# A change to a kernel

A Trainium2 kernel in raw Bass. Each change is traced through the code before it is run; then its result is given, and at the end why.

## The inputs

The reference program's inputs, by name, type and shape:

~~~text
x: float32 [128, 128, 128]
adj: float32 [128, 128, 128]
L0_gnn_W: float32 [128, 128]
L0_gnn_b: float32 [128]
L0_ffn_Wr: float32 [128, 8]
L0_ffn_br: float32 [8]
L0_ffn_ln_g: float32 [8, 128]
L0_ffn_ln_b: float32 [8, 128]
L0_ffn_W1: float32 [8, 128, 512]
L0_ffn_b1: float32 [8, 512]
L0_ffn_W2: float32 [8, 512, 128]
L0_ffn_b2: float32 [8, 128]
~~~

## The kernel

This version passes the check below. Parts that the changes do not touch are left out, as marked.

~~~python
# ... lines 1 to 8 stand in the diff
P = 128
EPS = 1e-5
TINY = 1.2e-38
WSCALE = 64.0
GPU = 4
# ... lines 14 to 21 stand in the diff
    if not isinstance(count, int) or count > 0:
        eng.wait_ge(sem, count)
class Time:
    def __init__(self, ring, i, k, active):
        self.ring, self.i, self.k, self.active = ring, i, k, active
    def unit(self, stage):
        m, r = self.i + (self.k - stage) // self.ring, (self.k - stage) % self.ring
        return self.ring * m + r, m, r
def steps(eng, ring, units, last_stage, step, start_round=None):
    def one(i, k, active):
        if k == 0 and start_round:
            start_round(i)
        step(Time(ring, i, k, active))
    def peeled(t):
        one(t // ring, t % ring, [0 <= t - s < units for s in range(last_stage + 1)])
    for t in range(2 * ring):
        peeled(t)
    with eng.Fori(2, units // ring) as i:
        for k in range(ring):
# ... lines 41 to 56 stand in the diff
    B, N, D = x.shape
    E, _, H = w1.shape
    HJ = H // P
    TOKENS = B * N
# ... lines 61 to 78 stand in the diff
    rows_u = rows[0:TOKENS, :].rearrange("(u c n) f -> u n c f", c=GPU, n=P)
    rows_c = rows[0:TOKENS, :].rearrange("(c n) f -> n c f", n=P)
    out_rows = out.rearrange("b n d -> (b n) d")
    with ExitStack() as ctx:
        def sb(name, shape, dt=F32, where=ctx):
# ... lines 84 to 90 stand in the diff
        iota_e = sb("iota_e", [P, B, E], BF16)
        ident_h = sb("ident_h", [P, P], F16)
# ... lines 93 to 96 left out
        gnn_w_in = sb("gnn_w_in", [P, P])
        gnn_v = sb("gnn_v", [P, P])
# ... lines 99 to 126 stand in the diff
            pair_rows = sb("pair_rows", [P, RING_A, GPU, 2 * D], where=a)
            adjT = sb("adjT", [P, 3, UW], where=a)
# ... lines 129 to 160 left out
        tiles_end = sb("tiles_end", [P, PAIRS])
# ... lines 162 to 166 left out
        based = onehot[:, :, :].rearrange("p q c -> p (q c)")[:, 0:ROUNDS * LISTS].rearrange(
            "p (n s) -> p n s", n=ROUNDS)
# ... lines 169 to 192 stand in the diff
        small_ld = sem("small_ld")
        w1_ld, w2_ld = ([sem(f"{n}_ld{half}") for half in range(2)] for n in ("w1", "w2"))
# ... lines 195 to 201 stand in the diff
         xnT_ok, lg_ps, lg_ok) = (sem("a_" + n) for n in (
# ... lines 203 to 224 stand in the diff
                eng.wait_ge(rows_st[r], 16 * ((UNITS - r + RING_A - 1) // RING_A))
        @block.sync
        def _(sp):
            def step(t):
# ... lines 229 to 252 left out
            sp.wait_ge(consts, CONSTS)
            sp.dma_start(rows[TOKENS:TOKENS + 1, :], zero_row[:, :]).then_inc(pad_st, 16)
            sp.wait_ge(wab_ok, 1)
            sp.dma_start(rows_c[:, :, 2 * D:2 * D + 2], wab[:, :, :]).then_inc(wab_st, 16)
            sp.wait_ge(pad_st, 16)
# ... lines 258 to 264 stand in the diff
            pool.memset(ident[:, :], 0.0).then_inc(ident_ok, 1)
# ... lines 266 to 271 stand in the diff
            pool.wait_ge(pool_ok, 2)
            def step(t):
# ... lines 274 to 290 left out
            def const(ins):
                ins.then_inc(consts, 1)
# ... lines 293 to 295 left out
            const(pool.affine_select(out=before[:, :], in_=before[:, :], compare_op=ALU.is_gt, fill=0.0,
                                     base=0, pattern=[[1, P]], channel_multiplier=-1))
            const(pool.memset(keep[:, :, 0], 0.0))
            const(pool.memset(ones_b[:, :], 1.0))
            for ap, pattern, base, per_row in ((iota_q, [[1, PAIRS], [0, B]], 0, 0),
# ... lines 301 to 319 stand in the diff
                made[0] += 1
                ins.then_inc(pool_link, 1)
                pool.wait_ge(pool_link, made[0])
            s = {n: t[:, :] for n, t in sm.items()}
            pool.wait_ge(share_ok, 1)
            then(pool.tensor_tensor(s["w2"], s["e"], s["w1"], ALU.mult))
            pool.tensor_tensor(s["t1"], s["first"], s["w1"], ALU.mult)
            then(pool.tensor_tensor(s["t2"], s["first"], s["w2"], ALU.mult))
# ... lines 328 to 330 left out
            pool.tensor_tensor(wab[:, :, 1], s["w1"], s["t2"], ALU.add).then_inc(wab_ok, 1)
            pool.wait_ge(list_ok, 1)
# ... lines 333 to 371 stand in the diff
                act.dma_start(dst, src).then_inc(loaded, 16)
            small(gnn_w_in[:, :], gnn_w, gnn_ld)
# ... lines 374 to 395 stand in the diff
                    ge(act, xs_ok, u + 1)
                    ge(act, agg_ps, u - 1)
                    for c in range(GPU):
                        last = act.activation(xd[:, r % 2, c], x_in[:, r, c], ACT.Identity,
                                              bias=nms[:, r % 2, c:c + 1], scale=xs[:, r % 2, c:c + 1])
# ... lines 401 to 414 left out
                if t.active[2]:
# ... lines 416 to 418 left out
                    act.activation(aggT[:, r % 2], bank[2][:, :], ACT.Copy).then_inc(agg_ok, 1)
                if t.active[STAT2 + 1]:
                    u, m, r = t.unit(STAT2 + 1)
# ... lines 422 to 428 stand in the diff
                if t.active[7]:
                    u, m, r = t.unit(7)
                    ge(act, xnT_ps, u + 1)
# ... lines 432 to 452 stand in the diff
                    if c % DVE_STEP != DVE_STEP - 1:
                        if c >= 8 or not isinstance(n, int):
                            act.wait_ge(acc_ps, WB * n + (c - 7))
                        act.activation(hi_step[:, c % 8], iota_hi[:, :], ACT.Sign,
                                       bias=sm["step_bias"][:, bass.ds(WB * n + c, 1)]).then_inc(step_ok, 1)
# ... lines 458 to 509 stand in the diff
                if t.active[0]:
                    u, m, r = t.unit(0)
# ... lines 512 to 543 left out
                if t.active[7]:
# ... lines 545 to 548 left out
                    for c in range(GPU):
                        last = pe.transpose(bank[6][:, c * P:(c + 1) * P], pair_rows[:, r, c, 0:D], ident[:, :])
                    last.then_inc(xnT_ps, 1)
# ... lines 552 to 562 stand in the diff
                      stop=True).then_inc(prefix_ps, 1)
            pe.wait_ge(rank_ok, 1)
# ... lines 565 to 567 left out
            with pe.Fori(0, ROUNDS // 2) as n2:
                for half in range(2):
                    n = 2 * n2 + half
                    pe.wait_ge(acc_used, n + 1)
                    for c in range(WB):
                        pe.wait_ge(hot_ok, WB * n + (c + 1))
                        if c % DVE_STEP != DVE_STEP - 1:
                            pe.wait_ge(step_ok, ACT_STEPS * n + (c - c // DVE_STEP + 1))
# ... lines 576 to 639 stand in the diff
            dve.tensor_reduce(gnn_u[:, 0:1], gnn_w_in[:, :], AX.X, ALU.add).then_inc(gnn_sum, 1)
            dve.wait_ge(gnn_sum, 1)
            dve.tensor_scalar(gnn_u[:, 1:2], gnn_b_col[:, :], gnn_u[:, 0:1], 1.0 / D, ALU.subtract,
                              ALU.mult).then_inc(gnn_sum, 1)
            def step(t):
# ... lines 645 to 700 left out
                if t.active[1]:
# ... lines 702 to 704 left out
                    dve.scalar_tensor_tensor(nms[:, r1 % 2], mr[:, r1 % 2], 1.0, dinv[:, r1], ALU.add,
                                             ALU.mult).then_inc(xs_ok, 1)
                if t.active[STAT2 + 1]:
                    ge(dve, rt_ok, u5 + 1)
                    dve.tensor_tensor(ratio[:, r5], rt[:, r5 % 2], y[:, par, 2 * GPU:3 * GPU],
# ... lines 710 to 716 stand in the diff
                if t.active[8]:
                    u8, _, r8 = t.unit(8)
# ... lines 719 to 725 left out
            def then(ins):
                made[0] += 1
                ins.then_inc(link, 1)
                dve.wait_ge(link, made[0])
# ... lines 730 to 752 left out
            then(dve.tensor_scalar(s["b"], s["b"], float(E - 1), None, ALU.add))
            then(dve.tensor_scalar(s["t3"], s["a"], -0.5, E - 1.5, ALU.mult, ALU.add))
# ... lines 755 to 765 stand in the diff
                                   q_h[:, :].unsqueeze(1).to_broadcast([P, PAIRS, B]), ALU.is_equal))
            flat = "p q c -> p (q c)"
# ... lines 768 to 784 left out
            then(dve.tensor_reduce(s["slot"], slots[:, :, :].rearrange("p q c -> p c q"), AX.X, ALU.add))
            dve.wait_ge(rank_ps, 1)
            then(dve.tensor_tensor(s["slot"], s["slot"], bank[5][:, 0:B], ALU.add))
            then(dve.tensor_copy(slot_i[:, :], s["slot"]))
# ... lines 789 to 814 left out
            hot(ROUNDS - 1)
            keep_sums(ROUNDS - 2, 0)
# ... lines 817 to 827 stand in the diff
                dve.tensor_scalar(tb[:, :], tb[:, :], 1.0, None, ALU.add).then_inc(tiles_ok, 1)
            for some in (slice(0, FIRST), slice(FIRST, LISTS)):
# ... lines 830 to 839 left out
                                       ALU.mult))
                dve.scalar_tensor_tensor(list_i[:, some], list_f[:, some], -1.0, list_t[:, some], ALU.add,
# ... lines 842 to 881 stand in the diff
    import concourse.bacc as bacc
# ... lines 883 to 893 left out
~~~

## The check

Each version is built for the chip and then run in the instruction-level simulator with its race detector on. The run must end, and the outputs must be finite and agree with the reference within bounds. A version can fail by a data race, a semaphore race, a deadlock, NaN or inf, wrong values, a read of memory that it has not written, or a refusal by the build. The simulator fills memory that was never written with NaN and refuses most reads of bytes that still belong to an earlier tile. The race detector takes semaphore waits and drains, with what follows from them, as order. Queue order serves between TensorE's matmuls and transposes, except in the row-tile case below; on another engine it does not order a compute instruction's write after an earlier compute instruction's read, whatever the distance. It also counts as data races, when nothing orders them, two engines on one PSUM bank and 32-partition quadrant, reads included; two matmuls from different row tiles of one tiling mode into one bank and quadrant; and two Pool instructions in which different Q7 cores both read or both write the same 16 partitions, the cores being counted from each operand's start partition. A wait on an engine's compute instruction covers its earlier compute instructions. Most reads of SBUF or PSUM bytes last written under another tensor's name are refused, padding included.

## Change 1, to the kernel above

~~~diff
--- before.py
+++ after.py
@@ -1,8 +1,9 @@
+import itertools
 from contextlib import ExitStack
 import concourse.bass as bass
 from concourse import mybir
 F32, F16, BF16 = mybir.dt.float32, mybir.dt.float16, mybir.dt.bfloat16
-I32, U32 = mybir.dt.int32, mybir.dt.uint32
+I32, U32, U8 = mybir.dt.int32, mybir.dt.uint32, mybir.dt.uint8
 ALU = mybir.AluOpType
 ACT = mybir.ActivationFunctionType
 AX = mybir.AxisListType
@@ -14,8 +15,10 @@
 DVE_STEP = 5
 ACT_XN = 2
 WB = 16
-RING_A, RING_B = 6, 6
-W1_STAGE, W2_STAGE = 3, 4
+RING_A, RING_B = 6, 8
+AHEAD = 6
+HINTS, HINT_EVERY = 6, 8
+WEIGHTS_AT = 0
 def ge(eng, sem, count, most=None):
     if isinstance(count, int) and most is not None:
         count = min(count, most)
@@ -41,16 +44,29 @@
             one(i, k, [True] * (last_stage + 1))
     for t in range(units // ring * ring, units + last_stage):
         peeled(t)
-class Offsets:
-    def __init__(self, eng, name, table, most):
-        self.eng, self.table, self.most = eng, table, most
-        self.regs = [eng.alloc_register(f"{name}_offset{n}") for n in range(2 * (RING_B + 1))]
-    def load(self, i):
-        at = self.table[:, :, :].rearrange("o t n -> o (t n)")
-        self.eng.load(self.regs, at[0:1, bass.ds(2 * RING_B * i, 2 * (RING_B + 1))])
-        self.values = [self.eng.snap(reg, min_val=0, max_val=self.most) for reg in self.regs]
-    def of(self, t, stage, n):
-        return self.values[2 * (t.k - stage + W2_STAGE) + n]
+class Weights:
+    def __init__(self, eng, table, tensor, stride, order):
+        self.eng, self.table, self.stride = eng, table, stride
+        self.bytes = tensor[:, :, :].rearrange("p e n -> p (e n)").bitcast(U8)
+        self.regs = [eng.alloc_register(f"expert{n}") for n in range(4)]
+        self.at, self.order, self.count = {}, order, 0
+    def load(self, u):
+        if u not in self.at:
+            flat = self.table[:, :, :].rearrange("o t n -> o (t n)")
+            self.eng.load(self.regs, flat[0:1, 2 * u:2 * u + 4])
+            for k, reg in enumerate(self.regs):
+                self.at.setdefault(u + k // 2, []).append(self.eng.snap(
+                    reg, min_val=0, max_val=7 * self.stride, guaranteed_mod_val=0, out_of_modulus=256))
+    def ahead(self):
+        for u, n, place in itertools.islice(self.order, HINTS):
+            self.load(u)
+            self.eng.to_reg(self.at[u][n] + (WEIGHTS_AT + 2 * place))
+    def of(self, u, n, place):
+        return self.bytes[:, bass.ds(self.at[u][n] + 2 * place, 2 * P)].bitcast(F16)
+    def used(self):
+        self.count += 1
+        if self.count % HINT_EVERY == 0:
+            self.ahead()
 def pick(ap, u):
     return ap[bass.ds(u, 1)].rearrange("o n c d -> (o n) c d")
 def gnn_moe(nc, x, adj, gnn_w, gnn_b, wr, br, ln_g, ln_b, w1, b1, w2, b2, out):
@@ -61,18 +77,17 @@
     UNITS = B // GPU
     UW = GPU * P
     PAIRS = E * (E - 1) // 2
-    SUBS = 2
-    TW = SUBS * P
-    TILES = (TOKENS + PAIRS * (TW - 1)) // TW
-    LISTS = TILES * SUBS
+    TW = P
+    LISTS = (TOKENS + PAIRS * (TW - 1)) // TW
     ROW = 2 * D + 2
     PAD_ROW = TOKENS
     ROUNDS = B // WB
-    FIRST = 2 * SUBS * RING_B
+    FIRST = 2 * RING_B
     ACT_STEPS = WB - WB // DVE_STEP
     LW = 104
-    BIAS = 2 * HJ
-    assert N == P and D == P and B == P and H % TW == 0
+    W1H, W1L, W2H, W2L, B2 = 0, H, 2 * H, 3 * H, 4 * H
+    WPE = 4 * H + D
+    assert N == P and D == P and B == P and H % TW == 0 and P < LISTS <= 2 * P
     rows = nc.dram_tensor("token_rows", [TOKENS + 1, ROW], F32).ap()
     x_u = x.rearrange("(u c) n d -> u n c d", c=GPU)
     adj_u = adj.rearrange("(u c) n m -> u n c m", c=GPU)
@@ -84,7 +99,12 @@
             return where.enter_context(nc.sbuf_tensor(name, shape, dt))
         def sem(name):
             return ctx.enter_context(nc.semaphore(name))
+        wts = sb("wts", [P, E, WPE], F16)
         ident = sb("ident", [P, P])
+        lean = sb("lean", [P, P])
+        mix = sb("mix", [P, E, P])
+        last_row = sb("last_row", [1, P])
+        ones_2 = sb("ones_2", [P, P], F16)
         before = sb("before", [P, P], BF16)
         ones_b = sb("ones_b", [P, P], BF16)
         neg_half = sb("neg_half", [P, 4 * GPU])
@@ -99,28 +119,26 @@
         gnn_b_col = sb("gnn_b_col", [P, 1])
         gnn_u = sb("gnn_u", [P, 2])
         gnn_v_in = sb("gnn_v_in", [P, P])
+        wr_in = sb("wr_in", [P, E])
         wr_sb = sb("wr_sb", [P, LW])
         br_all = sb("br_all", [P, E])
         ln_in = sb("ln_in", [2 * E, P])
         lnT = sb("lnT", [P, 2 * E])
-        b1_in = sb("b1_in", [E * HJ, P])
-        b2_in = sb("b2_in", [E, D])
-        biases = sb("biases", [P, E, BIAS])
+        b2_in = sb("b2_in", [64, E, D])
+        b2_h = sb("b2_h", [64, E, D], F16)
         w1_f = sb("w1_f", [P, E, H])
         w2_f = sb("w2_f", [P, E, H])
         w_s = sb("w_s", [P, E, H])
-        w1_s = sb("w1_s", [P, E, 2, H], F16)
-        w2_s = sb("w2_s", [P, E, 2, H], F16)
+        b1_in = w_s[0:1, :, :].rearrange("p e h -> p (e h)")
         gelu_first = sb("gelu_first", [1, 1])
         zero_row = sb("zero_row", [1, ROW])
         iota_q = sb("iota_q", [P, PAIRS, B], F16)
         keep = sb("keep", [P, PAIRS, B], F16)
-        iota_t = sb("iota_t", [P, 1])
+        iota_t = sb("iota_t", [P, 2])
         a_ends = sb("a_ends", [P, E - 1])
         logits = sb("logits", [P, B, E])
         list_i = sb("list_i", [P, LISTS], I32)
-        pe_at = sb("pe_at", [1, TILES + 3 * RING_B, 2], I32)
-        act_at = sb("act_at", [1, TILES + 3 * RING_B, 2], I32)
+        pe_at = sb("pe_at", [1, LISTS + 1, 2], I32)
         with ExitStack() as a:
             x_in = sb("x_in", [P, RING_A, GPU, P], where=a)
             adj_in = sb("adj_in", [P, RING_A, GPU, P], where=a)
@@ -169,24 +187,21 @@
         found = by_round[:, ROUNDS * (LISTS + 1):ROUNDS * (2 * LISTS + 1)].rearrange("p (n s) -> p n s", n=ROUNDS)
         list_f = sb("list_f", [P, LISTS])
         list_t = sb("list_t", [P, LISTS])
-        after = sb("after", [P, PAIRS])
-        q_of = sb("q_of", [P, 1])
-        ta = sb("ta", [P, 1])
-        tb = sb("tb", [P, 1])
+        after = sb("after", [P, 2, PAIRS])
+        q_of = sb("q_of", [P, 2])
+        ta = sb("ta", [P, 2])
+        tb = sb("tb", [P, 2])
         with ExitStack() as early:
             rank = sb("rank", [P, PAIRS, B], F16, where=early)
-        tile_row = sb("tile_row", [P, RING_B, SUBS, ROW])
-        get_idx = sb("get_idx", [P, RING_B, SUBS], I32)
-        put_idx = sb("put_idx", [P, RING_B, SUBS], I32)
-        xh = sb("xh", [P, 2, TW], F16)
-        xl = sb("xl", [P, 2, TW], F16)
-        hid = sb("hid", [P, 2, HJ, TW])
-        hid_h = sb("hid_h", [P, 2, 2, HJ, TW], F16)
-        hid_l = sb("hid_l", [P, 2, 2, HJ, TW], F16)
-        yT = sb("yT", [P, 2, 2, TW])
-        part = sb("part", [P, 2, SUBS, D])
-        result = sb("result", [P, RING_B, SUBS, D])
-        bank = [ctx.enter_context(nc.psum_tensor(f"bank{n}", [P, 512], F32)) for n in range(8)]
+        tile_row = sb("tile_row", [P, RING_B, ROW])
+        xh = sb("xh", [P, 3, P], F16)
+        xl = sb("xl", [P, 3, P], F16)
+        hid_h = sb("hid_h", [P, 3, 2, HJ, P], F16)
+        hid_l = sb("hid_l", [P, 3, 2, HJ, P], F16)
+        part = sb("part", [P, 2, D])
+        result = sb("result", [P, RING_B, D])
+        banks = ctx.enter_context(nc.psum_tensor("banks", [P, 8, 512], F32))
+        bank = [banks[:, n, :] for n in range(8)]
         x_ld = [sem(f"x_ld{r}") for r in range(RING_A)]
         adj_ld = [sem(f"adj_ld{r}") for r in range(RING_A)]
         rows_st = [sem(f"rows_st{r}") for r in range(RING_A)]
@@ -195,7 +210,7 @@
         pad_st, wab_st = sem("pad_st"), sem("wab_st")
         filled, consts = sem("filled"), sem("consts")
         wr_zero, gnn_ld, gnn_sum = sem("wr_zero"), sem("gnn_ld"), sem("gnn_sum")
-        ident_ok, pool_ok = sem("ident_ok"), sem("pool_ok")
+        ident_ok, pool_ok, lean_ok = sem("ident_ok"), sem("pool_ok"), sem("lean_ok")
         prep_ps, prep_ok = sem("prep_ps"), sem("prep_ok")
         (stats_ok, mv_ok, ve_ok, z_ok, y_ok, dinv_ok, xs_ok, xd_ok, adjT_ps, adjT_ok, agg_ps,
          agg_ok, gnn_ps, relu_ok, x1_ok, nm2_ok, xn_ok, xn_act_ok, rt_ok, ratio_ok, xnT_ps,
@@ -203,22 +218,22 @@
              "stats", "mv", "ve", "z", "y", "dinv", "xs", "xd", "adjT_ps", "adjT", "agg_ps", "agg",
              "gnn_ps", "relu", "x1", "nm2", "xn", "xn_act", "rt", "ratio", "xnT_ps", "xnT",
              "lg_ps", "lg"))
-        link, pool_link, gap_ok, exp_ok, share_ok, wab_ok, count_ok, prefix_ps, tiles_ok, tiles_ps, bias_ok, rank_ok, rank_ps = (
+        link, pool_link, gap_ok, exp_ok, share_ok, wab_ok, count_ok, prefix_ps, tiles_ok, tiles_ps, rank_ok, rank_ps = (
             sem("r_" + n) for n in ("link", "pool_link", "gap", "exp", "share", "wab", "count", "prefix_ps",
-                                    "tiles", "tiles_ps", "bias", "rank", "rank_ps"))
-        slot_ok, hot_ok, step_ok, acc_ps, acc_used, list_ok, table_ok, shift_ps = (sem("r_" + n) for n in (
-            "slot", "hot", "step", "acc_ps", "acc_used", "list", "table", "shift_ps"))
+                                    "tiles", "tiles_ps", "rank", "rank_ps"))
+        slot_ok, hot_ok, step_ok, acc_ps, acc_used, list_ok, table_ok = (sem("r_" + n) for n in (
+            "slot", "hot", "step", "acc_ps", "acc_used", "list", "table"))
         scaled_ok, high_ok, low_ok = sem("w_scaled"), sem("w_high"), sem("w_low")
+        mix_ps, mix_ok, b2_ok = sem("w_mix_ps"), sem("w_mix"), sem("w_b2")
         row_ld = [sem(f"row_ld{r}") for r in range(RING_B)]
         out_st = [sem(f"out_st{r}") for r in range(RING_B)]
-        (get_idx_ok, put_idx_ok, xT_ps, xh_ok, xl_ok, z_ps, hid_ok, hh_ok, hl_ok, y_ps, yT_ok, back_ps,
-         part_ok, res_ok) = (sem("b_" + n) for n in (
-             "get_idx", "put_idx", "xT_ps", "xh", "xl", "z_ps", "hid", "hh", "hl", "y_ps", "yT",
-             "back_ps", "part", "res"))
+        (xT_ps, xh_ok, xl_ok, z_ps, hh_ok, hid_ok, hl_ok, y_ps, part_ok, res_ok) = (sem("b_" + n) for n in (
+            "xT_ps", "xh", "xl", "z_ps", "hh", "hid", "hl", "y_ps", "part", "res"))
         STAT2 = 5
         STEPS_A = UNITS + STAT2
-        SMALL = 6
-        CONSTS = 13
+        SMALL = 7
+        LEAN = 9
+        CONSTS = 12
         block = ctx.enter_context(nc.Block())
         def rows_left(eng):
             for r in range(RING_A):
@@ -258,7 +273,7 @@
             sp.wait_ge(wab_st, 16)
             rows_left(sp)
             for r in range(RING_B):
-                sp.wait_ge(out_st[r], 16 * SUBS * ((TILES - r + RING_B - 1) // RING_B))
+                sp.wait_ge(out_st[r], 16 * ((LISTS - r + RING_B - 1) // RING_B))
         @block.gpsimd
         def _(pool):
             pool.memset(wr_sb[:, :], 0.0).then_inc(wr_zero, 1)
@@ -266,6 +281,17 @@
             pool.wait_ge(ident_ok, 1)
             pool.affine_select(out=ident[:, :], in_=ident[:, :], compare_op=ALU.not_equal, fill=1.0, base=0,
                                pattern=[[-1, P]], channel_multiplier=1).then_inc(ident_ok, 1)
+            pool.affine_select(out=lean[:, :], in_=ident[:, :], compare_op=ALU.not_equal, fill=-1.0, base=1 - P,
+                               pattern=[[0, P]], channel_multiplier=1).then_inc(lean_ok, 1)
+            pool.memset(last_row[:, :], 0.0).then_inc(lean_ok, 1)
+            pool.memset(ones_2[:, :], 0.0).then_inc(lean_ok, 1)
+            pool.memset(wts[:, :, B2:WPE], 0.0).then_inc(lean_ok, 1)
+            pool.wait_ge(lean_ok, 4)
+            pool.memset(lean[:, P - 1:P], 0.0).then_inc(lean_ok, 1)
+            pool.memset(last_row[:, P - 1:P], WSCALE).then_inc(lean_ok, 1)
+            pool.memset(ones_2[0:1, :], 1.0).then_inc(lean_ok, 1)
+            pool.memset(ones_2[32:33, :], 1.0).then_inc(lean_ok, 1)
+            pool.memset(pair_rows[:, :, :, D - 1:D], 1.0).then_inc(lean_ok, 1)
             pool.memset(neg_half[:, :], -0.5).then_inc(pool_ok, 1)
             pool.iota(iota_e[...], pattern=[[0, B], [1, E]], base=-E, channel_multiplier=0,
                       allow_small_or_imprecise_dtypes=True).then_inc(pool_ok, 1)
@@ -301,19 +327,19 @@
                                                (iota_lo, [[1, P]], 0, 0), (iota_hi, [[1, LISTS + 1]], -1, 0),
                                                (number, [[P, WB]], 1, 1),
                                                (round_base, [[WB * P, ROUNDS]], 0, 0),
-                                               (iota_t, [[1, 1]], 0, 1)):
+                                               (iota_t, [[P, 2]], 0, 1)):
                 const(pool.iota(ap[...], pattern=pattern, base=base, channel_multiplier=per_row,
                                 allow_small_or_imprecise_dtypes=True))
             const(pool.memset(zero_row[:, :], 0.0))
             const(pool.memset(pe_at[:, :, :], 0))
-            const(pool.memset(act_at[:, :, :], 0))
             for a in range(E - 1):
                 end = sum(E - 1 - n for n in range(a + 1))
                 last = pool.memset(a_ends[:, a:a + 1], float(end))
             const(last)
-            for n, split in enumerate((w1_s, w2_s)):
-                pool.wait_ge(high_ok, n + 1)
-                pool.tensor_tensor(split[:, :, 1, :], w_s[:, :, :], split[:, :, 0, :],
+            for n, (high, low) in enumerate(((W1H, W1L), (W2H, W2L))):
+                ge(pool, scaled_ok, E)
+                ge(pool, high_ok, n)
+                pool.tensor_tensor(wts[:, :, low:low + H], w_s[:, :, :], wts[:, :, high:high + H],
                                    ALU.subtract).then_inc(low_ok, 1)
             made = [0]
             def then(ins):
@@ -333,39 +359,28 @@
             pool.wait_ge(wab_st, 16)
             pool.wait_ge(pad_st, 16)
             rows_left(pool)
-            last_row, last_token = pool.to_reg(TOKENS), pool.to_reg(TOKENS - 1)
-            def step_b(t):
-                if t.active[1]:
-                    u1, _, r1 = t.unit(1)
-                    ge(pool, get_idx_ok, u1 + 1)
-                    ge(pool, res_ok, u1 - RING_B + 1)
-                if t.active[0]:
-                    u, m, r = t.unit(0)
-                    ge(pool, row_ld[r], 16 * SUBS * m)
-                    pool.tensor_copy(get_idx[:, r, :], list_i[:, bass.ds(SUBS * u, SUBS)]).then_inc(get_idx_ok, 1)
-                if t.active[1]:
-                    for sub in range(SUBS):
-                        pool.indirect_dma_start(
-                            tile_row[:, r1, sub, :], None, rows[:, :],
-                            bass.IndirectOffsetOnAxis(ap=get_idx[:, r1, sub:sub + 1].bitcast(U32), axis=0),
-                            bounds_check=last_row, oob_is_err=False).then_inc(row_ld[r1], 16)
-                pool.wait_ge(list_ok, 1 if isinstance(t.i, int) and (t.i, t.k) < (1, RING_B - 1) else 2)
-                if t.active[6]:
-                    u6, _, r6 = t.unit(6)
-                    ge(pool, res_ok, u6 + 1)
-                    ge(pool, put_idx_ok, u6 + 1)
-                if t.active[5]:
-                    u, m, r = t.unit(5)
-                    ge(pool, out_st[r], 16 * SUBS * m)
-                    pool.tensor_copy(put_idx[:, r, :], list_i[:, bass.ds(SUBS * u, SUBS)]).then_inc(put_idx_ok, 1)
-                if t.active[6]:
-                    for sub in range(SUBS):
-                        pool.indirect_dma_start(
-                            out_rows,
-                            bass.IndirectOffsetOnAxis(ap=put_idx[:, r6, sub:sub + 1].bitcast(U32), axis=0),
-                            result[:, r6, sub, :], None,
-                            bounds_check=last_token, oob_is_err=False).then_inc(out_st[r6], 16)
-            steps(pool, RING_B, TILES, 6, step_b)
+            last_row_at, last_token = pool.to_reg(TOKENS), pool.to_reg(TOKENS - 1)
+            def gather(u):
+                r, m = u % RING_B, u // RING_B
+                ge(pool, res_ok, u - RING_B + 1)
+                pool.indirect_dma_start(
+                    tile_row[:, r, :], None, rows[:, :],
+                    bass.IndirectOffsetOnAxis(ap=list_i[:, u:u + 1].bitcast(U32), axis=0),
+                    bounds_check=last_row_at, oob_is_err=False).then_inc(row_ld[r], 16)
+            def scatter(u):
+                r, m = u % RING_B, u // RING_B
+                pool.wait_ge(res_ok, u + 1)
+                pool.indirect_dma_start(
+                    out_rows, bass.IndirectOffsetOnAxis(ap=list_i[:, u:u + 1].bitcast(U32), axis=0),
+                    result[:, r, :], None,
+                    bounds_check=last_token, oob_is_err=False).then_inc(out_st[r], 16)
+            for u in range(AHEAD):
+                gather(u)
+            pool.wait_ge(list_ok, 2)
+            for u in range(LISTS):
+                if u + AHEAD < LISTS:
+                    gather(u + AHEAD)
+                scatter(u)
         @block.scalar
         def _(act):
             def small(dst, src, loaded):
@@ -374,22 +389,30 @@
             small(gnn_b_col[:, :], gnn_b.rearrange("(d a) -> d a", a=1), gnn_ld)
             small(ln_in[0:E, :], ln_g, small_ld)
             small(ln_in[E:2 * E, :], ln_b, small_ld)
-            small(b1_in[:, :], b1.rearrange("e (j p) -> (e j) p", p=P), small_ld)
-            small(b2_in[:, :], b2, small_ld)
+            small(b1_in, b1.rearrange("(o e) h -> o (e h)", o=1), small_ld)
+            small(b2_in[0:1], b2.rearrange("(o e) d -> o e d", o=1), small_ld)
+            small(b2_in[32:33], b2.rearrange("(o e) d -> o e d", o=1), small_ld)
             small(br_all[:, :], br.partition_broadcast(P), small_ld)
-            act.wait_ge(wr_zero, 1)
-            small(wr_sb[:, 0:E], wr, small_ld)
+            small(wr_in[:, :], wr, small_ld)
             act.wait_ge(gnn_sum, 2)
             act.activation(gnn_v_in[:, :], gnn_w_in[:, :], ACT.Identity, bias=gnn_u[:, 1:2]).then_inc(gnn_sum, 1)
             act.wait_ge(ident_ok, 2)
             act.activation(ident_h[:, :], ident[:, :], ACT.Copy)
             act.wait_ge(prep_ps, 1)
             act.activation(gnn_v[:, :], bank[7][:, 0:P], ACT.Copy)
-            act.activation(lnT[:, 0:E], bank[7][:, P:P + E], ACT.Copy, scale=WSCALE)
-            act.activation(lnT[:, E:2 * E], bank[7][:, P + E:P + 2 * E], ACT.Copy)
-            act.activation(biases[:, :, 0:HJ], bank[7][:, 2 * P:2 * P + E * HJ].rearrange(
-                "p (e j) -> p e j", j=HJ), ACT.Copy)
-            act.activation(biases[:, :, HJ], bank[7][:, 3 * P:3 * P + E], ACT.Copy).then_inc(prep_ok, 1)
+            act.activation(lnT[:, :], bank[7][:, P:P + 2 * E], ACT.Copy, scale=WSCALE).then_inc(mix_ok, 1)
+            act.wait_ge(wr_zero, 1)
+            act.activation(wr_sb[:, 0:E], bank[7][:, P + 2 * E:P + 3 * E], ACT.Copy).then_inc(prep_ok, 1)
+            act.wait_ge(mix_ok, 1)
+            for e in range(E):
+                last = act.activation(mix[:, e, :], lean[:, :], ACT.Copy, scale=lnT[:, e:e + 1])
+            last.then_inc(mix_ok, 1)
+            act.wait_ge(mix_ok, 2)
+            act.activation(mix[:, :, P - 1], lnT[:, E:2 * E], ACT.Copy).then_inc(mix_ok, 1)
+            act.wait_ge(small_ld, 16 * SMALL)
+            act.wait_ge(lean_ok, LEAN)
+            act.activation(b2_h[32:33], b2_in[32:33], ACT.Copy, scale=WSCALE)
+            act.activation(wts[0:1, :, B2:WPE], b2_in[0:1], ACT.Copy, scale=WSCALE).then_inc(b2_ok, 1)
             def step(t):
                 if t.active[2]:
                     u, m, r = t.unit(2)
@@ -422,7 +445,7 @@
                     par = (r + STAT2) % 2
                     ge(act, nm2_ok, u + 1)
                     for c in range(GPU - ACT_XN, GPU):
-                        last = act.activation(pair_rows[:, r, c, 0:D], pair_rows[:, r, c, D:2 * D], ACT.Identity,
+                        last = act.activation(pair_rows[:, r, c, 0:D - 1], pair_rows[:, r, c, D:2 * D - 1], ACT.Identity,
                                               bias=nm2[:, r % 2, c:c + 1],
                                               scale=y[:, par, 3 * GPU + c:3 * GPU + c + 1])
                     last.then_inc(xn_act_ok, 1)
@@ -432,21 +455,19 @@
                     ge(act, lg_ps, u - 1)
                     act.activation(xnT[:, r % 2], bank[6][:, :], ACT.Copy).then_inc(xnT_ok, 1)
             steps(act, RING_A, UNITS, 7, step)
-            for half in w1_ld:
-                act.wait_ge(half, 16)
             for e in range(E):
-                last = act.activation(w_s[:, e, :], w1_f[:, e, :], ACT.Copy, scale=lnT[:, e:e + 1])
-            last.then_inc(scaled_ok, 1)
-            act.wait_ge(scaled_ok, 1)
-            act.activation(w1_s[:, :, 0, :], w_s[:, :, :], ACT.Copy).then_inc(high_ok, 1)
+                act.wait_ge(mix_ps, e + 1)
+                act.activation(w_s[:, e, :], bank[6 + e % 2], ACT.Copy)
+                last = act.activation(wts[:, e, W1H:W1H + H], bank[6 + e % 2], ACT.Copy)
+                last.then_inc(scaled_ok, 1)
             act.wait_ge(gap_ok, 1)
             act.activation(sm["e"][:, :], sm["t1"][:, :], ACT.Exp).then_inc(exp_ok, 1)
             act.wait_ge(low_ok, 1)
             for half in w2_ld:
                 act.wait_ge(half, 16)
             act.activation(w_s[:, :, :], w2_f[:, :, :], ACT.Copy, scale=WSCALE).then_inc(scaled_ok, 1)
-            act.wait_ge(scaled_ok, 2)
-            act.activation(w2_s[:, :, 0, :], w_s[:, :, :], ACT.Copy).then_inc(high_ok, 1)
+            act.wait_ge(scaled_ok, E + 1)
+            act.activation(wts[:, :, W2H:W2H + H], w_s[:, :, :], ACT.Copy).then_inc(high_ok, 1)
             act.wait_ge(slot_ok, 1)
             def steps_of_round(n):
                 for c in range(WB):
@@ -458,52 +479,35 @@
             steps_of_round(0)
             with act.Fori(1, ROUNDS) as n:
                 steps_of_round(n)
-            act.wait_ge(bias_ok, 1)
-            act.activation(gelu_first[:, :], biases[0:1, 0, 0:1], ACT.Gelu)
+            act.activation(gelu_first[:, :], neg_half[0:1, 0:1], ACT.Gelu)
             act.wait_ge(tiles_ps, 1)
             act.wait_ge(consts, CONSTS)
             for n in range(2):
-                for at, size in ((pe_at, 2 * H), (act_at, BIAS)):
-                    last = act.activation(at[:, W2_STAGE:W2_STAGE + TILES, n], bank[0][0:1, n * P:n * P + TILES],
-                                          ACT.Copy, scale=float(size))
+                last = act.activation(pe_at[:, 0:LISTS, n], bank[0][0:1, 2 * n * P:2 * n * P + LISTS],
+                                      ACT.Copy, scale=float(2 * WPE))
             last.then_inc(table_ok, 1)
-            act.wait_ge(table_ok, 1)
-            bias_of = biases[:, :, :].rearrange("p e n -> p (e n)")
-            act_offset = Offsets(act, "act", act_at, BIAS * (E - 1))
-            def expert(t, n):
-                if t.active[3]:
-                    u, m, r = t.unit(3)
-                    e = act_offset.of(t, W1_STAGE, n)
-                    ge(act, hl_ok, 2 * u + n - 1)
-                    for j in range(HJ):
-                        if j % 2 == 0:
-                            ge(act, z_ps, 4 * u + (2 * n + j // 2 + 1))
-                        last = act.activation(hid[:, n, j], bank[2 * n + j // 2][:, j % 2 * TW:(j % 2 + 1) * TW],
-                                              ACT.Gelu, bias=bias_of[:, bass.ds(e + j, 1)], scale=1.0 / WSCALE)
-                    last.then_inc(hid_ok, 1)
-                if t.active[4]:
-                    u, m, r = t.unit(4)
-                    e = act_offset.of(t, W2_STAGE, n)
-                    ge(act, y_ps, 2 * u + n + 1)
-                    ge(act, back_ps, u - 1)
-                    act.activation(yT[:, r % 2, n], bank[5 + n][:, 0:TW], ACT.Identity,
-                                   bias=bias_of[:, bass.ds(e + HJ, 1)], scale=1.0 / WSCALE).then_inc(yT_ok, 1)
-            def step_b(t):
-                expert(t, 0)
-                if t.active[2]:
-                    u, m, r = t.unit(2)
-                    ge(act, xT_ps, u + 1)
-                    ge(act, z_ps, 4 * u - 4)
-                    act.activation(xh[:, r % 2], bank[4][:, 0:TW], ACT.Copy).then_inc(xh_ok, 1)
-                expert(t, 1)
-            steps(act, RING_B, TILES, 4, step_b, start_round=act_offset.load)
+            def high_x(u):
+                act.wait_ge(xT_ps, u + 1)
+                ge(act, z_ps, u - 2)
+                act.activation(xh[:, u % 3], bank[4 + u % 2][:, 0:P], ACT.Copy).then_inc(xh_ok, 1)
+            high_x(0)
+            high_x(1)
+            for u in range(LISTS):
+                z = banks[:, 2 * (u % 2):2 * (u % 2) + 2, :].rearrange("p n (j t) -> p n j t", t=P)
+                act.wait_ge(z_ps, u + 1)
+                ge(act, y_ps, u - 2)
+                act.activation(hid_h[:, u % 3], z, ACT.Gelu, scale=1.0 / WSCALE).then_inc(hh_ok, 1)
+                act.wait_ge(hh_ok, u + 1)
+                act.activation(z, z, ACT.Gelu, scale=1.0 / WSCALE).then_inc(hid_ok, 1)
+                if u + 2 < LISTS:
+                    high_x(u + 2)
         @block.tensor
         def _(pe):
             pe.wait_ge(small_ld, 16 * SMALL)
             pe.wait_ge(ident_ok, 2)
             pe.transpose(bank[7][:, P:P + 2 * E], ln_in[:, :], ident[0:2 * E, 0:2 * E])
-            pe.transpose(bank[7][:, 2 * P:2 * P + E * HJ], b1_in[:, :], ident[0:E * HJ, 0:E * HJ])
-            pe.transpose(bank[7][:, 3 * P:3 * P + E], b2_in[:, :], ident[0:E, 0:E])
+            pe.wait_ge(lean_ok, LEAN)
+            pe.matmul(bank[7][:, P + 2 * E:P + 3 * E], lean[:, :], wr_in[:, :], start=True, stop=True)
             pe.wait_ge(gnn_sum, 3)
             pe.transpose(bank[7][:, 0:P], gnn_v_in[:, :], ident[:, :]).then_inc(prep_ps, 1)
             def step(t):
@@ -552,11 +556,13 @@
             steps(pe, RING_A, UNITS, 8, step)
             for half in w1_ld:
                 pe.wait_ge(half, 16)
-            for n in range(E * HJ):
-                e, j = divmod(n, HJ)
-                last = pe.matmul(bank[0][:, n:n + 1], w1_f[:, e, j * P:(j + 1) * P], lnT[:, E + e:E + e + 1],
-                                 start=True, stop=True)
-            last.then_inc(shift_ps, 1)
+            pe.wait_ge(mix_ok, 3)
+            pe.wait_ge(lg_ok, UNITS)
+            for e in range(E):
+                ge(pe, scaled_ok, e - 1)
+                pe.matmul(bank[6 + e % 2], mix[:, e, :], w1_f[:, e, :], start=True, stop=False)
+                pe.matmul(bank[6 + e % 2], last_row[:, :], b1_in[:, e * H:(e + 1) * H], start=False,
+                          stop=True).then_inc(mix_ps, 1)
             pe.wait_ge(count_ok, 1)
             pe.matmul(bank[1][:, 0:PAIRS], before[:, :], row_count[:, :], start=True, stop=True)
             pe.matmul(bank[2][:, 0:PAIRS], ones_b[:, :], row_count[:, :], start=True,
@@ -576,64 +582,68 @@
                         pe.matmul(bank[3 + half][:, 0:LISTS + 1], lo_hot[:, c % 8], hi_step[:, c % 8],
                                   start=(c == 0), stop=(c == WB - 1)).then_inc(acc_ps, 1)
             pe.wait_ge(tiles_ok, 2)
-            pe.matmul(bank[0][0:1, 0:P], ta[:, :], ident[:, :], start=True, stop=True)
-            pe.matmul(bank[0][0:1, P:2 * P], tb[:, :], ident[:, :], start=True, stop=True).then_inc(tiles_ps, 1)
+            for n, t in enumerate((ta, tb)):
+                for col in range(2):
+                    last = pe.matmul(bank[0][0:1, (2 * n + col) * P:(2 * n + col + 1) * P], t[:, col:col + 1],
+                                     ident[:, :], start=True, stop=True)
+            last.then_inc(tiles_ps, 1)
             pe.wait_ge(low_ok, 2)
+            pe.wait_ge(b2_ok, 2)
             pe.wait_ge(table_ok, 1)
-            w1_at = w1_s[:, :, :, :].rearrange("p e l h -> p (e l h)")
-            w2_at = w2_s[:, :, :, :].rearrange("p e l h -> p (e l h)")
-            pe_offset = Offsets(pe, "pe", pe_at, 2 * H * (E - 1))
-            def expert(t, n):
-                if t.active[3]:
-                    u, m, r = t.unit(3)
-                    at = pe_offset.of(t, W1_STAGE, n)
-                    ge(pe, xh_ok, u + 1)
-                    ge(pe, xl_ok, u + 1)
-                    ge(pe, hid_ok, 2 * u + n - 1)
-                    for j in range(HJ):
-                        o = bank[2 * n + j // 2][:, j % 2 * TW:(j % 2 + 1) * TW]
-                        high = w1_at[:, bass.ds(at + j * P, P)]
-                        pe.matmul(o, high, xh[:, r % 2], start=True, stop=False)
-                        pe.matmul(o, high, xl[:, r % 2], start=False, stop=False)
-                        last = pe.matmul(o, w1_at[:, bass.ds(at + (H + j * P), P)], xh[:, r % 2],
-                                         start=False, stop=True)
-                        if j % 2 == 1:
-                            last.then_inc(z_ps, 1)
-                if t.active[4]:
-                    u, m, r = t.unit(4)
-                    at = pe_offset.of(t, W2_STAGE, n)
-                    ge(pe, yT_ok, 2 * u + n - 1)
-                    ge(pe, hl_ok, 2 * u + n + 1)
-                    o = bank[5 + n][:, 0:TW]
-                    for j in range(HJ):
-                        high = w2_at[:, bass.ds(at + j * P, P)]
-                        pe.matmul(o, high, hid_h[:, r % 2, n, j], start=(j == 0), stop=False)
-                        pe.matmul(o, high, hid_l[:, r % 2, n, j], start=False, stop=False)
-                        last = pe.matmul(o, w2_at[:, bass.ds(at + (H + j * P), P)], hid_h[:, r % 2, n, j],
-                                         start=False, stop=(j == HJ - 1))
+            def places():
+                for u in range(LISTS + 2):
+                    if u < LISTS:
+                        for n in range(2):
+                            for j in range(HJ):
+                                yield u, n, W1H + j * P
+                                yield u, n, W1L + j * P
+                    if u >= 2:
+                        for n in range(2):
+                            yield u - 2, n, B2
+                            for j in range(HJ):
+                                yield u - 2, n, W2H + j * P
+                                yield u - 2, n, W2L + j * P
+            weights = Weights(pe, pe_at, wts, 2 * WPE, places())
+            def mm(out, stationary, moving, start, stop):
+                last = pe.matmul(out, stationary, moving, start=start, stop=stop)
+                weights.used()
+                return last
+            def turn(u):
+                pe.wait_ge(row_ld[u % RING_B], 16 * (u // RING_B + 1))
+                ge(pe, xl_ok, u - 1)
+                pe.transpose(bank[4 + u % 2][:, 0:P], tile_row[:, u % RING_B, 0:D], ident[:, :]).then_inc(xT_ps, 1)
+            for _ in range(4):
+                weights.ahead()
+            turn(0)
+            turn(1)
+            for u in range(LISTS + 2):
+                if u < LISTS:
+                    weights.load(u)
+                    pe.wait_ge(xl_ok, u + 1)
+                    ge(pe, hl_ok, u - 1)
+                    for n in range(2):
+                        for j in range(HJ):
+                            o = banks[:, 2 * (u % 2) + n, j * P:(j + 1) * P]
+                            high = weights.of(u, n, W1H + j * P)
+                            mm(o, high, xh[:, u % 3], True, False)
+                            mm(o, high, xl[:, u % 3], False, False)
+                            last = mm(o, weights.of(u, n, W1L + j * P), xh[:, u % 3], False, True)
+                    last.then_inc(z_ps, 1)
+                if u + 2 < LISTS:
+                    turn(u + 2)
+                if u >= 2:
+                    v = u - 2
+                    pe.wait_ge(hl_ok, v + 1)
+                    ge(pe, res_ok, v - 1)
+                    for n in range(2):
+                        o = bank[6 + v % 2][:, n * D:(n + 1) * D]
+                        mm(o, ones_2[:, :], weights.of(v, n, B2), True, False)
+                        for j in range(HJ):
+                            high = weights.of(v, n, W2H + j * P)
+                            mm(o, hid_h[:, v % 3, n, j], high, False, False)
+                            mm(o, hid_h[:, v % 3, n, j], weights.of(v, n, W2L + j * P), False, False)
+                            last = mm(o, hid_l[:, v % 3, n, j], high, False, j == HJ - 1)
                     last.then_inc(y_ps, 1)
-            def step_b(t):
-                expert(t, 0)
-                if t.active[5]:
-                    u, m, r = t.unit(5)
-                    ge(pe, yT_ok, 2 * u + 2)
-                    ge(pe, res_ok, u)
-                    for sub in range(SUBS):
-                        for n in range(2):
-                            last = pe.transpose(bank[7][:, (SUBS * sub + n) * D:(SUBS * sub + n + 1) * D],
-                                                yT[:, r % 2, n, sub * P:(sub + 1) * P], ident[:, :])
-                    last.then_inc(back_ps, 1)
-                if t.active[2]:
-                    u, m, r = t.unit(2)
-                    ge(pe, row_ld[r], 16 * SUBS * (m + 1))
-                    ge(pe, xh_ok, u)
-                    ge(pe, xl_ok, u)
-                    for sub in range(SUBS):
-                        last = pe.transpose(bank[4][:, sub * P:(sub + 1) * P], tile_row[:, r, sub, 0:D],
-                                            ident[:, :])
-                    last.then_inc(xT_ps, 1)
-                expert(t, 1)
-            steps(pe, RING_B, TILES, 5, step_b, start_round=pe_offset.load)
         @block.vector
         def _(dve):
             dve.wait_ge(gnn_ld, 32)
@@ -710,7 +720,7 @@
                                       ALU.mult).then_inc(ratio_ok, 1)
                 if t.active[STAT2 + 1]:
                     for c in range(GPU - ACT_XN):
-                        last = dve.tensor_scalar(pair_rows[:, r5, c, 0:D], pair_rows[:, r5, c, D:2 * D],
+                        last = dve.tensor_scalar(pair_rows[:, r5, c, 0:D - 1], pair_rows[:, r5, c, D:2 * D - 1],
                                                  mv2[:, r5 % 2, c, 0:1], y[:, par, 3 * GPU + c:3 * GPU + c + 1],
                                                  ALU.subtract, ALU.mult)
                     last.then_inc(xn_ok, 1)
@@ -755,11 +765,11 @@
             then(dve.tensor_tensor(s["t3"], s["t3"], s["a"], ALU.mult))
             then(dve.tensor_tensor(q_h[:, :], s["t3"], s["b"], ALU.add))
             dve.wait_ge(exp_ok, 1)
-            then(dve.tensor_scalar(s["t2"], s["e"], 1.0, None, ALU.add))
+            then(dve.tensor_scalar(s["t2"], s["e"], WSCALE, WSCALE, ALU.mult, ALU.add))
             dve.reciprocal(s["w1"], s["t2"]).then_inc(share_ok, 1)
-            dve.wait_ge(shift_ps, 1)
-            dve.tensor_tensor(biases[:, :, 0:HJ], biases[:, :, 0:HJ],
-                              bank[0][:, 0:E * HJ].rearrange("p (e j) -> p e j", j=HJ), ALU.add).then_inc(bias_ok, 1)
+            dve.wait_ge(b2_ok, 1)
+            dve.scalar_tensor_tensor(wts[32:33, :, B2:WPE], b2_in[32:33], WSCALE, b2_h[32:33], ALU.mult,
+                                     ALU.subtract).then_inc(b2_ok, 1)
             rows_left(dve)
             dve.wait_ge(consts, CONSTS)
             then(dve.tensor_tensor(onehot[:, :, :], iota_q[:, :, :],
@@ -817,11 +827,13 @@
             keep_sums(ROUNDS - 1, 1)
             dve.wait_ge(acc_used, 2 + ROUNDS)
             def tiles_experts():
-                then(dve.tensor_scalar(after[:, :], tiles_end[:, :], iota_t[:, :], None, ALU.is_le))
-                then(dve.tensor_reduce(q_of[:, :], after[:, :], AX.X, ALU.add))
+                then(dve.tensor_tensor(after[:, :, :], tiles_end[:, :].unsqueeze(1).to_broadcast([P, 2, PAIRS]),
+                                       iota_t[:, :].unsqueeze(2).to_broadcast([P, 2, PAIRS]), ALU.is_le))
+                then(dve.tensor_reduce(q_of[:, :], after[:, :, :], AX.X, ALU.add))
                 then(dve.tensor_scalar(q_of[:, :], q_of[:, :], float(PAIRS - 1), None, ALU.min))
-                then(dve.tensor_scalar(after[:, 0:E - 1], a_ends[:, :], q_of[:, :], None, ALU.is_le))
-                then(dve.tensor_reduce(ta[:, :], after[:, 0:E - 1], AX.X, ALU.add))
+                then(dve.tensor_tensor(after[:, :, 0:E - 1], a_ends[:, :].unsqueeze(1).to_broadcast([P, 2, E - 1]),
+                                       q_of[:, :].unsqueeze(2).to_broadcast([P, 2, E - 1]), ALU.is_le))
+                then(dve.tensor_reduce(ta[:, :], after[:, :, 0:E - 1], AX.X, ALU.add))
                 then(dve.tensor_scalar(tb[:, :], ta[:, :], 0.5, -(E - 1.5), ALU.mult, ALU.add))
                 then(dve.tensor_tensor(tb[:, :], tb[:, :], ta[:, :], ALU.mult))
                 then(dve.tensor_tensor(tb[:, :], tb[:, :], q_of[:, :], ALU.add))
@@ -842,40 +854,34 @@
                                          ALU.add).then_inc(list_ok, 1)
                 if some.start == 0:
                     tiles_experts()
-            def split(t, n):
-                if t.active[3]:
-                    u, m, r = t.unit(3)
-                    ge(dve, y_ps, 2 * u + n - 3)
-                    ge(dve, hid_ok, 2 * u + n + 1)
-                    dve.tensor_copy(hid_h[:, r % 2, n], hid[:, n]).then_inc(hh_ok, 1)
-                    ge(dve, hh_ok, 2 * u + n + 1)
-                    dve.tensor_tensor(hid_l[:, r % 2, n], hid[:, n], hid_h[:, r % 2, n],
-                                      ALU.subtract).then_inc(hl_ok, 1)
-            def step_b(t):
-                split(t, 0)
-                if t.active[2]:
-                    u, m, r = t.unit(2)
-                    ge(dve, xh_ok, u + 1)
-                    ge(dve, z_ps, 4 * u - 4)
-                    dve.tensor_tensor(xl[:, r % 2], bank[4][:, 0:TW], xh[:, r % 2], ALU.subtract).then_inc(xl_ok, 1)
-                if t.active[5]:
-                    u, m, r = t.unit(5)
-                    ge(dve, back_ps, u + 1)
-                    for sub in range(SUBS):
-                        o = bank[7][:, SUBS * sub * D:(SUBS * sub + 1) * D]
-                        last = dve.scalar_tensor_tensor(part[:, r % 2, sub], o, tile_row[:, r, sub, 2 * D:2 * D + 1],
-                                                        tile_row[:, r, sub, D:2 * D], ALU.mult, ALU.add)
-                    last.then_inc(part_ok, 1)
-                    ge(dve, part_ok, u + 1)
-                    ge(dve, out_st[r], 16 * SUBS * m)
-                    for sub in range(SUBS):
-                        o = bank[7][:, (SUBS * sub + 1) * D:(SUBS * sub + 2) * D]
-                        last = dve.scalar_tensor_tensor(result[:, r, sub], o,
-                                                        tile_row[:, r, sub, 2 * D + 1:2 * D + 2],
-                                                        part[:, r % 2, sub], ALU.mult, ALU.add)
-                    last.then_inc(res_ok, 1)
-                split(t, 1)
-            steps(dve, RING_B, TILES, 5, step_b)
+            def low_x(u):
+                dve.wait_ge(xh_ok, u + 1)
+                ge(dve, z_ps, u - 2)
+                dve.tensor_tensor(xl[:, u % 3], bank[4 + u % 2][:, 0:P], xh[:, u % 3],
+                                  ALU.subtract).then_inc(xl_ok, 1)
+            def combine(u):
+                r, m = u % RING_B, u // RING_B
+                y_n = [bank[6 + u % 2][:, n * D:(n + 1) * D] for n in range(2)]
+                dve.wait_ge(y_ps, u + 1)
+                dve.scalar_tensor_tensor(part[:, u % 2], y_n[0], tile_row[:, r, 2 * D:2 * D + 1],
+                                         tile_row[:, r, D:2 * D], ALU.mult, ALU.add).then_inc(part_ok, 1)
+                dve.wait_ge(part_ok, u + 1)
+                ge(dve, out_st[r], 16 * m)
+                dve.scalar_tensor_tensor(result[:, r], y_n[1], tile_row[:, r, 2 * D + 1:2 * D + 2],
+                                         part[:, u % 2], ALU.mult, ALU.add).then_inc(res_ok, 1)
+            low_x(0)
+            low_x(1)
+            for u in range(LISTS):
+                z_u = banks[:, 2 * (u % 2):2 * (u % 2) + 2, :].rearrange("p n (j t) -> p n j t", t=P)
+                dve.wait_ge(hid_ok, u + 1)
+                ge(dve, y_ps, u - 2)
+                dve.tensor_tensor(hid_l[:, u % 3], z_u, hid_h[:, u % 3], ALU.subtract).then_inc(hl_ok, 1)
+                if u + 2 < LISTS:
+                    low_x(u + 2)
+                if u >= 2:
+                    combine(u - 2)
+            combine(LISTS - 2)
+            combine(LISTS - 1)
 def kernel(x, adj, L0_gnn_W, L0_gnn_b, L0_ffn_Wr, L0_ffn_br, L0_ffn_ln_g, L0_ffn_ln_b, L0_ffn_W1,
            L0_ffn_b1, L0_ffn_W2, L0_ffn_b2):
     import numpy as np
~~~

### Trace

1. Hunks in order.
- Header and constants: itertools, U8, RING_B 8, AHEAD 6, HINTS.
- Class `Weights` replaces `Offsets`: byte offsets held in registers.
- Shapes: TW = 128, one list per unit, FIRST 16, WPE = 4H + D.
- Buffers: `wts`, `lean`, `mix`, `last_row`, `ones_2`, `wr_in`, `b2_h` are added, `b2_in` becomes [64, E, D], `b1_in` becomes a view of `w_s`, and `pe_at` is [1, LISTS+1, 2].
- Phase B buffers shrink to single tiles, and PSUM becomes one tensor `banks`.
- Semaphores `lean_ok`, `mix_ps`, `mix_ok`, `b2_ok` are added. SMALL is 7, LEAN 9, CONSTS 12.
- SP: the out_st total changes.
- Pool: nine `lean_ok` instructions, a changed low split, unrolled gathers and scatters.
- ACT: new preparation, xn of width D-1, the w_s and wts writes, an unrolled Gelu loop.
- PE: lean and mix matmuls, the table matmuls, an unrolled loop with register offsets.
- DVE: b2 low part, two-column tile tables, `low_x` and `combine`.

2. Sizes. With B = N = 128, E = 8 and H = 512: PAIRS = 28, LISTS = (16384 + 28*127)//128 = 155, which satisfies 128 < 155 <= 256. WPE = 2176, so the stride is 4352 bytes = 17*256, matching `out_of_modulus=256`. `load(154)` reads entries 308 to 311 of 312, and entry 155 was zeroed by `pool.memset(pe_at...)`. These indices are in bounds.

3. Counts. SMALL: ln_g, ln_b, b1, two b2, br, wr = 7. CONSTS loses the `act_at` memset, so 13 becomes 12. `lean_ok`: affine_select, `last_row`, `ones_2` and `wts` make 4; after the wait five more make 9 = LEAN. `mix_ok` goes 1, 2, 3 and PE waits for 3. `b2_ok` is 1 from ACT and 2 from DVE. All agree.

4. Start of Pool. The lines are: memset ident (ident_ok 1), `pool.wait_ge(ident_ok, 1)`, `pool.affine_select(out=ident[:, :], ...).then_inc(ident_ok, 1)`, and directly after it `pool.affine_select(out=lean[:, :], in_=ident[:, :], ...)`. Is there a wait for ident_ok 2 between the write of `ident` and its read? The hunk prints these lines without a gap, and none stands there. The next Pool wait is `pool.wait_ge(lean_ok, 4)`, after the read. The detector takes semaphore waits and drains as order, and a Pool write followed at once by a Pool read has neither. The memset before it was followed by a wait for this same kind of dependency. Both operands start at partition 0, so each core reads what it wrote itself; that softens the case on silicon but supplies no wait. This is an unordered read after write of `ident`.

5. The next Pool group. After `lean_ok` 4 come memset `lean[:, P-1:P]`, `last_row[:, P-1:P]`, `ones_2[0:1, :]`, `ones_2[32:33, :]` and `pair_rows[:, :, :, D-1:D]`, with no wait between them. With cores counted from the operand's start partition, `ones_2[32:33]` is written at partition 32 by core 0. The `lean` and `pair_rows` memsets start at partition 0, so core 2 writes partitions 32 to 47 in them. Different Q7 cores therefore write the same 16 partitions in Pool instructions that nothing orders. The check names that as a data race, even though the bytes differ. This is a second finding of the same kind.

6. Mathematics of the mix. `lean` is the identity on 0..126, its last row is -1, and its last column is 0. As the stationary operand it gives rhs[m] - rhs[127], and row 127 gives 0. A row of xn sums to zero, so dropping its last element is exact up to rounding. Position 127 holds 1.0 and meets the row sum(b*W) + b1, scaled by 64 through `lnT` and `last_row`. The shares are divided by 64 through `WSCALE, WSCALE` in t2, which undoes the 64 on W2 and b2. The values look sound where the lines are printed; lines 645 to 700 are left out.

7. `b1_in` aliases `w_s[0:1]`. Matmul e reads columns of expert e, and ACT writes `w_s[:, e, :]` only after `mix_ps` e+1. Expert e+1's bias is untouched by then, so this closes. Banks 6 and 7: matmul e = 2 waits `scaled_ok` 1, and ACT's inc for e = 0 covers both of its reads.

8. Phase B, PSUM. At u = 0 PE writes banks 0 and 1. At u = 2 it waits `hl_ok` 1, and DVE's last read of z0 carries that inc. ACT's two Gelus are ordered by `hh_ok`, and DVE reads z after `hid_ok`. For banks 4 and 5, `turn(2)` waits `xl_ok` 1, and xl followed xh. For banks 6 and 7, v = 2 waits `res_ok` 1. The last trips u = 155 and 156 do v = 153 and 154, and DVE ends with `combine(153)` and `combine(154)`.

9. Three-deep buffers. xh slot 0 at u = 3 waits `z_ps` 1. hid_h slot 0 at u = 3 waits `y_ps` 1, and hid_l the same. For a cycle: ACT at u = 3 needs y_ps 1, PE issues v = 0 at u = 2 after hl_ok 1, and DVE needs only hid_ok 1 for that. No cycle appears.

10. Gathers. gather(8) waits `res_ok` 1 and is issued at u = 2, after scatter(1) has waited 2. The first 6 gathers use list columns below FIRST = 16, and later ones follow `list_ok` 2. DVE reads tile_row through xl and y, downstream of PE's row_ld wait.

11. Weighing. The later pipeline and the counts close. What remains is at the start of Pool: the `ident` read with no wait for ident_ok 2, met first, and then the `ones_2[32:33]` memset beside full-partition memsets. Both are independent of timing luck for a detector that goes by waits. Register pressure from `Weights` and a semantic slip in the left-out lines are lesser risks. The forecast is a data race on Pool.

Verdict before the run: it fails with a data race (chance of passing: 20 in 100).

### Result

The version failed with a data race.

~~~text
RaceCondition: Single-core race (core 0)
READ(ident) without proper synchronization with prior op WRITE(ident) which is Pool instruction #8, but this READ is only synchronized with Pool instructions through #6.
Prior Instruction I-322 :  PL TensorScalarAffineSelect out=[dt.float32@ident_set:[[128, 128], [1, 128]]] in=[R[Pool_val_1065353216_323], dt.float32@ident_set:[[128, 128], [1, 128]]] base=0 pattern=[[-1, 128]] channel_multiplier=1 compare_op=AluOpType.not_equal fill_value=nan  update:S[ident_ok]++1
Current Instruction I-325 :  PL TensorScalarAffineSelect out=[dt.float32@lean_set:[[128, 128], [1, 128]]] in=[R[Pool_val_-1082130432_326], dt.float32@ident_set:[[128, 128], [1, 128]]] base=-127 pattern=[[0, 128]] channel_multiplier=1 compare_op=AluOpType.not_equal fill_value=nan  update:S[lean_ok]++1
~~~

## Trying a fix

Step 4 found this fault: the write of `ident` is I-322, Pool instruction #8, and the `lean` select I-325 reads it while synchronized only through #6. A wait for `ident_ok` 2 must stand between them. Step 5's `ones_2[32:33]` memset also needs waits on both sides.

~~~diff
--- before.py
+++ after.py
@@ -282,4 +282,5 @@
             pool.affine_select(out=ident[:, :], in_=ident[:, :], compare_op=ALU.not_equal, fill=1.0, base=0,
                                pattern=[[-1, P]], channel_multiplier=1).then_inc(ident_ok, 1)
+            pool.wait_ge(ident_ok, 2)
             pool.affine_select(out=lean[:, :], in_=ident[:, :], compare_op=ALU.not_equal, fill=-1.0, base=1 - P,
                                pattern=[[0, P]], channel_multiplier=1).then_inc(lean_ok, 1)
@@ -291,5 +292,7 @@
             pool.memset(last_row[:, P - 1:P], WSCALE).then_inc(lean_ok, 1)
             pool.memset(ones_2[0:1, :], 1.0).then_inc(lean_ok, 1)
+            pool.wait_ge(lean_ok, 7)
             pool.memset(ones_2[32:33, :], 1.0).then_inc(lean_ok, 1)
+            pool.wait_ge(lean_ok, 8)
             pool.memset(pair_rows[:, :, :, D - 1:D], 1.0).then_inc(lean_ok, 1)
             pool.memset(neg_half[:, :], -0.5).then_inc(pool_ok, 1)
~~~

The first wait orders the `ident` write before its read. The waits for `lean_ok` 7 and 8 separate the memset at partition 32 from the full-partition memsets before and after it. All three counts come from Pool instructions already issued, so no deadlock arises, and LEAN stays 9. The main risk is a later fault that this early stop hid, in the left-out lines or the register use of `Weights`. Chance of passing: 66 in 100.

The patched version passed the check.

The pass confirms that the three waits leave no fault the simulator sees; the patched version was not run on a chip. The wait for `ident_ok` 2 cures the reported read. The waits for `lean_ok` 7 and 8 were never tested alone, so the run does not prove that they were needed. Pool gives up the overlap of these neighbouring instructions.

## Why change 1 failed

The rule comes from the check: waits and drains count as order, and queue order serves between TensorE's matmuls and transposes, except in the row-tile case, but not between these two Pool compute instructions. In the kernel before the change, the next Pool instruction printed was `pool.memset(neg_half...)`, which does not touch `ident`, and the printed readers on ACT and PE waited for `ident_ok` 2.

Whether the reported read of `ident` would go wrong on a chip is unclear. Both operands start at partition 0, so each core reads what it wrote. The Trainium skill's GPSIMD page (GPSIMD Engine Reference) reports stale reads for partitions that a different core wrote.

The trace in hindsight. The forecast before the run was right. Step 4 decided it and names the pair in the message.

Step 9 is false in "DVE needs only hid_ok 1 for that": `low_x(0)` and `low_x(1)` come first and wait for `xh_ok` 1 and 2, and PE at u = 2 also waits for `xl_ok` 3. Those are fed earlier, so no cycle follows. Step 10 is false in "DVE reads tile_row through xl and y": `low_x` reads a bank and `xh`; only `combine` reads `tile_row`, after `y_ps`.

Step 5's second fault was not reported, as the run stopped first, and it was not run alone. In the patched version waits for `lean_ok` 7 and 8 enclose the memset of `ones_2[32:33]`. The pass settles steps 7 to 10 for the simulator, apart from those two remarks. Step 6 leaned partly on left-out lines.

To carry over. When a Pool instruction is added that reads a buffer an earlier Pool instruction writes, look for a wait or drain between them that covers the writer. A wait on the writer's own increment or on that of a later Pool compute instruction does. Where two Pool instructions with no such order between them have operands that start at different partitions, count the cores from each operand's start partition too.
